# A change to a kernel

A Trainium2 kernel in raw Bass. Each change is traced through the code before it is run; then its result is given, and at the end why.

## The inputs

The reference program's inputs, by name, type and shape:

~~~text
x: float32 [4, 128, 128, 128]
L0_conv_ln0_g: float32 [128]
L0_conv_ln0_b: float32 [128]
L0_conv_ln1_g: float32 [128]
L0_conv_ln1_b: float32 [128]
L0_conv_ln2_g: float32 [128]
L0_conv_ln2_b: float32 [128]
L0_conv_W_out: float32 [128, 128]
L0_conv_W_whiten: float32 [128, 128]
L0_conv_W_key: float32 [512, 128]
L0_conv_W_recep: float32 [128, 128]
L0_conv_W_value: float32 [128, 512]
L0_ffn_router_w: float32 [128, 8]
L0_ffn_router_b: float32 [8]
L0_ffn_expert_w: float32 [8, 128, 128]
L0_ffn_expert_b: float32 [8, 128]
~~~

## The kernel

This version passes the check below.

~~~python
from contextlib import ExitStack
import concourse.bass as bass
from concourse import mybir
P = 128
TILES = 4
TOKENS = TILES * P
SLOTS = 2
UNROLL = 4
ACT = mybir.ActivationFunctionType
ALU = mybir.AluOpType
F32 = mybir.dt.float32
F32R = mybir.dt.float32r
U32 = mybir.dt.uint32
EPS_CHANNEL = 1e-6
EPS = 1e-5
DEPTH = 7
FIRST_LOOPED = 9
X, T0, T1, X1 = range(4)
Z3_TURN, Z2_TURN = 0, 1
SCALAR_TILE = 1
BLOCK = 32
PAIRS = 3
TANH_BLOCK = 1
def metaformer_layer(
    nc: bass.Bass,
    x: bass.AP,
    ln0_g: bass.AP,
    ln0_b: bass.AP,
    ln1_g: bass.AP,
    ln1_b: bass.AP,
    ln2_g: bass.AP,
    ln2_b: bass.AP,
    w_out_t: bass.AP,
    w_whiten: bass.AP,
    w_key_t: bass.AP,
    w_recep_t: bass.AP,
    w_value_t: bass.AP,
    router_w: bass.AP,
    router_b: bass.AP,
    expert_w: bass.AP,
    expert_b: bass.AP,
    identity: bass.AP,
    out: bass.AP,
):
    B, C, H, W = x.shape
    HID = w_key_t.shape[1]
    HB = HID // P
    E = router_w.shape[1]
    HALF = E // 2
    PER_IMAGE = H * W // TOKENS
    GROUPS = B * PER_IMAGE
    CHUNKS = 2 * TILES
    VECTOR_TILES = [t for t in range(TILES) if t != SCALAR_TILE]
    VECTORS = TILES - 1
    QUADS = P // BLOCK
    assert C == P and H * W % TOKENS == 0 and HALF * P == TOKENS and HB == 4 and E == 8
    ROUNDS = (GROUPS - 3 - FIRST_LOOPED) // UNROLL
    last_looped = FIRST_LOOPED + ROUNDS * UNROLL
    swapped = {GROUPS - 3: GROUPS - 2, GROUPS - 2: GROUPS - 3}
    x_groups = x.rearrange("b c h w -> b c (h w)").rearrange("b c (n t) -> c b n t", t=TOKENS)
    out_groups = out.rearrange("b c h w -> b c (h w)").rearrange("b c (n t) -> c b n t", t=TOKENS)
    with ExitStack() as ctx:
        def sb(name, shape, dt=F32):
            return ctx.enter_context(nc.sbuf_tensor(name, shape, dt))
        def sem(name):
            return ctx.enter_context(nc.semaphore(name))
        psum = ctx.enter_context(nc.psum_tensor("psum", [P, 8 * TOKENS], F32))
        bank = [psum[:, i * TOKENS:(i + 1) * TOKENS] for i in range(8)]
        turn_a, att, value, turn_b = bank[0], bank[1], bank[2], bank[7]
        hidden = [bank[3], bank[4], bank[5], bank[6]]
        expert_means, rout_means = (bank[2], bank[6]), bank[7][:, 0:router_w.shape[1]]
        expert_pairs = [psum[:, i * TOKENS:(i + 2) * TOKENS] for i in (3, 5, 1)]
        def tiled(t):
            return t[:].rearrange("p (t c) -> p t c", t=TILES)
        ident = sb("ident", [P, P])
        over_c = sb("over_c", [P, P])
        less_over_c = sb("less_over_c", [P, P])
        minus_half = sb("minus_half", [P, 3, TILES])
        eps_rows = sb("eps_rows", [P, 4, TILES])
        expert_ids = sb("expert_ids", [P, 2, E])
        g0_row = sb("g0_row", [P, C])
        b0_row = sb("b0_row", [P, C])
        cols = sb("cols", [P, 5])
        g1_col, b1_col, g2_col, b2_col, b2_less_g2 = (cols[:, i:i + 1] for i in range(5))
        wout = sb("wout", [P, C])
        wvalue = sb("wvalue", [P, HB, C])
        mix_hi = sb("mix_hi", [P, HID], F32R)
        mix_lo = sb("mix_lo", [P, HID], F32R)
        exp_hi = sb("exp_hi", [P, E * C], F32R)
        exp_lo = sb("exp_lo", [P, E * C], F32R)
        rout_parts = sb("rout_parts", [P, 2, BLOCK], F32R)
        whiten = sb("whiten", [P, C])
        keyrecep = sb("keyrecep", [P, HID + C])
        raw_exp = sb("raw_exp", [P, E * C])
        raw_rout = sb("raw_rout", [P, E])
        exp_bias = sb("exp_bias", [1, E * C])
        rout_bias = sb("rout_bias", [1, E])
        merged = sb("merged", [P, HID + C])
        scaled = sb("scaled", [P, HID + C])
        full = sb("full", [P, HID + C])
        full_exp = sb("full_exp", [P, E * C])
        full_rout = sb("full_rout", [P, E])
        x_in = sb("x_in", [P, SLOTS, TOKENS])
        x_tok = sb("x_tok", [P, UNROLL, TILES, C])
        bn = sb("bn", [P, 4, TILES // 2, 6])
        var_eps = sb("var_eps", [P, 4, TILES])
        neg_mean = sb("neg_mean", [P, 4, TILES])
        rstd = sb("rstd", [P, 4, TILES])
        shift = sb("shift", [P, 4, TILES])
        centred = sb("centred", [P, TILES, C])
        t0 = sb("t0", [P, SLOTS, TILES, C])
        z1 = sb("z1", [P, TILES, C])
        silu = sb("silu", [P, TOKENS])
        t1 = sb("t1", [P, UNROLL, TILES, C])
        z2 = sb("z2", [P, TILES, C])
        z2_full = sb("z2_full", [P, TOKENS])
        z2_hi = sb("z2_hi", [P, TOKENS], F32R)
        z2_lo = sb("z2_lo", [P, TOKENS], F32R)
        relu = sb("relu", [P, HB, TOKENS])
        squared = sb("squared", [P, HB, TOKENS])
        gate_tanh = sb("gate_tanh", [P, TOKENS])
        gated_kv = sb("gated_kv", [P, TOKENS])
        x1 = sb("x1", [P, UNROLL, TILES, C])
        z3 = sb("z3", [P, TILES, C])
        z3_hi = sb("z3_hi", [P, TOKENS], F32R)
        z3_lo = sb("z3_lo", [P, TOKENS], F32R)
        logits = sb("logits", [P, TILES, BLOCK])
        top_logit = sb("top_logit", [P, TILES, 8])
        top_index = sb("top_index", [P, TILES, 8], U32)
        top_id = sb("top_id", [P, TILES, 2])
        logit_gap = sb("logit_gap", [P, TILES])
        gap_tanh = sb("gap_tanh", [P, TILES])
        top_prob = sb("top_prob", [P, TILES, 2])
        one_hot = sb("one_hot", [P, TILES, 2, E])
        gates = sb("gates", [P, TILES, E])
        weighted = sb("weighted", [P, UNROLL, E, TOKENS])
        paced = sb("paced", [P, 3, UNROLL])
        y_out = sb("y_out", [P, SLOTS, TOKENS])
        ident_loaded, rows_loaded, mix_loaded, experts_loaded = (
            sem(n) for n in ("ident_loaded", "rows_loaded", "mix_loaded", "experts_loaded"))
        fills_ready, constants_ready = sem("fills_ready"), sem("constants_ready")
        merged_done, mix_means_done, expert_means_done = (
            sem(n) for n in ("merged_done", "mix_means_done", "expert_means_done"))
        rows_doubled, b2_less_g2_ready, merged_ready, scaled_ready = (
            sem(n) for n in ("rows_doubled", "b2_less_g2_ready", "merged_ready", "scaled_ready"))
        full_ready, weights_hi_ready, weights_split = (sem(n) for n in ("full_ready", "weights_hi_ready", "weights_split"))
        x_loaded = [sem(f"x_loaded{i}") for i in range(SLOTS)]
        y_stored = [sem(f"y_stored{i}") for i in range(SLOTS)]
        z1_turned, z2_turned, z3_turned = (sem(n) for n in ("z1_turned", "z2_turned", "z3_turned"))
        att_done, recep_done, value_done, router_done = (
            sem(n) for n in ("att_done", "recep_done", "value_done", "router_done"))
        last_y_turned, last_y_ready = sem("last_y_turned"), sem("last_y_ready")
        key_done = sem("key_done")
        experts_done = sem("experts_done")
        x_tok_ready, z1_ready, silu_ready, z2_ready, z2_hi_ready = (
            sem(n) for n in ("x_tok_ready", "z1_ready", "silu_ready", "z2_ready", "z2_hi_ready"))
        z2_full_ready = sem("z2_full_ready")
        relu_ready, squared_ready = sem("relu_ready"), sem("squared_ready")
        gate_ready, z3_ready, z3_hi_ready, gap_tanh_ready, y_ready = (
            sem(n) for n in ("gate_ready", "z3_ready", "z3_hi_ready", "gap_tanh_ready", "y_ready"))
        weighted_scalar_ready = sem("weighted_scalar_ready")
        bn_ready, var_eps_ready = sem("bn_ready"), sem("var_eps_ready")
        bn_x1_ready, var_x1_ready = sem("bn_x1_ready"), sem("var_x1_ready")
        centred_ready, t0_ready, t1_ready, z2_lo_ready = (
            sem(n) for n in ("centred_ready", "t0_ready", "t1_ready", "z2_lo_ready"))
        gated_kv_ready, x1_ready, z3_lo_ready = (sem(n) for n in ("gated_kv_ready", "x1_ready", "z3_lo_ready"))
        logits_ready = sem("logits_ready")
        top_logit_ready, top_index_ready, logit_gap_ready, top_id_ready, top_prob_ready, one_hot_ready, one_hot_weighted, gates_ready = (
            sem(n) for n in ("top_logit_ready", "top_index_ready", "logit_gap_ready", "top_id_ready", "top_prob_ready",
                             "one_hot_ready", "one_hot_weighted", "gates_ready"))
        weighted_ready = sem("weighted_ready")
        rstd_t_ready, shift_t_ready = sem("rstd_t_ready"), sem("shift_t_ready")
        rstd_x1_ready, shift_x1_ready = sem("rstd_x1_ready"), sem("shift_x1_ready")
        carried_ready = sem("carried_ready")
        halves_added, quarters_added, experts_added = (
            sem(n) for n in ("halves_added", "quarters_added", "experts_added"))
        y_sum_ready = sem("y_sum_ready")
        def y_group(place):
            return swapped.get(place, place) if isinstance(place, int) else place
        def direct(g):
            return isinstance(g, int) and g >= GROUPS - 2
        def count(g, per=1, extra=0):
            return (g + 1) * per + extra
        def live(g):
            return 0 <= g < GROUPS if isinstance(g, int) else True
        def wait_for(eng, semaphore, g, per=1, extra=0):
            if live(g):
                eng.wait_ge(semaphore, count(g, per, extra))
        def wait_first(eng, *choices):
            for semaphore, g, per, extra in choices:
                if live(g):
                    eng.wait_ge(semaphore, count(g, per, extra))
                    return
        def wait_weighted(eng, g, t):
            if t == SCALAR_TILE:
                eng.wait_ge(weighted_scalar_ready, count(g))
            else:
                eng.wait_ge(weighted_ready, count(g - 1, VECTORS, VECTOR_TILES.index(t) + 1))
        def quad(t, i):
            return t[i * BLOCK:(i + 1) * BLOCK, :].rearrange("r (j n) -> r j n", j=QUADS)
        def quad_of(groups, g, i):
            image = groups[:, g // PER_IMAGE, g % PER_IMAGE, :]
            return image[:, i * P:(i + 1) * P].rearrange("(j r) n -> r j n", r=BLOCK)
        def block_order(t):
            return t.rearrange("p (j t a) -> p t j a", j=QUADS, t=TILES)
        def tokens_of(t, j):
            return t[:].rearrange("c (t j r) -> c j t r", t=TILES, j=QUADS)[:, j]
        def lasts(place):
            return sum(direct(y_group(i)) for i in range(place + 1))
        def y_count(place):
            return place + 1 - lasts(place) if isinstance(place, int) else count(place)
        def statistics_rows(s):
            rows = [row for row, g in ((X, s + 1), (T0, s), (T1, s - 1)) if live(g)]
            return (rows[0], rows[-1] + 1) if rows else None
        def run_steps(eng, step, prepare={}):
            for s in range(FIRST_LOOPED):
                if s in prepare:
                    prepare[s]()
                step(s, s % UNROLL)
            with nc.Fori(0, ROUNDS, engines=(eng.engine,), hint_back_edge=True, head_slot={eng.engine: 0}) as turn:
                for i in range(UNROLL):
                    step(turn * UNROLL + FIRST_LOOPED + i, (FIRST_LOOPED + i) % UNROLL)
            for s in range(last_looped, GROUPS + DEPTH):
                step(s, s % UNROLL)
        block = ctx.enter_context(nc.Block())
        @block.sync
        def _(sp):
            def load(dst, source, loaded):
                sp.dma_start(dst, source).then_inc(loaded, 16)
            def load_x(g, k):
                wait_for(sp, x_tok_ready, g - 2)
                for i in range(QUADS):
                    sp.dma_start(quad(x_in[:, k, :], i), quad_of(x_groups, g, i)).then_inc(x_loaded[k], 16)
            load(ident[:], identity, ident_loaded)
            load_x(0, 0)
            load(g0_row[:], ln0_g.unsqueeze(0).to_broadcast([P, C]), rows_loaded)
            load(b0_row[:], ln0_b.unsqueeze(0).to_broadcast([P, C]), rows_loaded)
            load(wout[:], w_out_t, rows_loaded)
            load_x(1, 1)
            for i, column in enumerate((ln1_g, ln1_b, ln2_g, ln2_b)):
                load(cols[:, i:i + 1], column.unsqueeze(1), mix_loaded)
            load(whiten[:], w_whiten, mix_loaded)
            load(keyrecep[:, 0:HID], w_key_t, mix_loaded)
            load(keyrecep[:, HID:], w_recep_t, mix_loaded)
            load(raw_exp[:].rearrange("p (e c) -> p e c", e=E), expert_w.rearrange("e d c -> d e c"), experts_loaded)
            load(raw_rout[:], router_w, experts_loaded)
            load(exp_bias[:], expert_b.rearrange("e c -> (e c)").unsqueeze(0), experts_loaded)
            load(rout_bias[:], router_b.unsqueeze(0), experts_loaded)
            load(wvalue[:], w_value_t.rearrange("(j p) c -> p j c", p=P), experts_loaded)
            def step(s, q):
                k = q % SLOTS
                if live(s + 3):
                    load_x(s + 3, 1 - k)
                place = s - 7
                if live(place):
                    g = y_group(place)
                    if direct(g):
                        sp.wait_ge(last_y_ready, lasts(place))
                        for i in range(QUADS):
                            rows = slice(i * BLOCK, (i + 1) * BLOCK)
                            sp.dma_start(out_groups[rows, g // PER_IMAGE, g % PER_IMAGE, :], y_out[rows, 1 - k, :]).then_inc(y_stored[1 - k], 16)
                    else:
                        sp.wait_ge(y_ready, y_count(place))
                        for i in range(QUADS):
                            sp.dma_start(quad_of(out_groups, g, i), quad(y_out[:, 1 - k, :], i)).then_inc(y_stored[1 - k], 16)
            load_x(2, 0)
            run_steps(sp, step)
            for k in range(SLOTS):
                sp.wait_ge(y_stored[k], 64 * ((GROUPS + 1 - k) // 2))
        @block.tensor
        def _(pe):
            def split_product(dst, lhs_hi, lhs_lo, rhs_hi, rhs_lo):
                pe.matmul(dst, lhs_hi, rhs_hi, start=True, stop=False)
                pe.matmul(dst, lhs_hi, rhs_lo, start=False, stop=False)
                return pe.matmul(dst, lhs_lo, rhs_hi, start=False, stop=True)
            def prepare_experts():
                pe.wait_ge(experts_loaded, 16 * EXPERT_LOADS)
                pe.wait_ge(t1_ready, 1)
                for h, means in enumerate(expert_means):
                    part = slice(h * TOKENS, (h + 1) * TOKENS)
                    pe.matmul(means[:], less_over_c[:], raw_exp[:, part], start=True, stop=False)
                    pe.matmul(means[:], over_c[0:1, :], exp_bias[:, part], start=False, stop=True)
                pe.matmul(rout_means, less_over_c[:], raw_rout[:], start=True, stop=False)
                pe.matmul(rout_means, over_c[0:1, :], rout_bias[:], start=False, stop=True).then_inc(expert_means_done, 1)
            def prepare_mix():
                pe.wait_ge(mix_loaded, 16 * MIX_LOADS)
                pe.wait_ge(fills_ready, 1)
                pe.matmul(bank[3][:], whiten[:], keyrecep[:, 0:HID], start=True, stop=True)
                pe.matmul(bank[4][:, 0:C], whiten[:], keyrecep[:, HID:], start=True, stop=True).then_inc(merged_done, 1)
                prepare_experts()
                pe.wait_ge(scaled_ready, 1)
                pe.matmul(bank[5][:], over_c[:], scaled[:, 0:HID], start=True, stop=True)
                pe.matmul(bank[0][:, 0:C], over_c[:], scaled[:, HID:], start=True, stop=True).then_inc(mix_means_done, 1)
                pe.wait_ge(weights_split, 1)
                pe.wait_ge(full_ready, 2)
            def await_experts():
                pe.wait_ge(weights_split, 2)
            def turn(dst, src_tile, done):
                for i in range(TILES):
                    last = pe.transpose(dst[:, i * P:(i + 1) * P], src_tile(i), ident[:])
                last.then_inc(done, 1)
            def turn_sum(dst, slot, done):
                for e in range(E + 1):
                    for i in range(TILES):
                        tok = slice(i * P, (i + 1) * P)
                        last = pe.matmul(dst[:, tok], weighted[:, slot, e, tok] if e < E else x1[:, slot, i, :], ident[:],
                                         is_transpose=True, start=(e == 0 and i == 0), stop=(e == E), skip_group_check=True)
                last.then_inc(done, 1)
            def step(s, q):
                k = q % SLOTS
                g = s - 3
                if live(g):
                    wait_for(pe, squared_ready, g, HB)
                    if live(s - 5):
                        wait_weighted(pe, s - 5, 2)
                    else:
                        wait_for(pe, gated_kv_ready, s - 4)
                for t in range(TILES):
                    g = s - 3
                    if live(g):
                        for j in range(HB):
                            last = pe.matmul(value[:, t * C:(t + 1) * C], squared[:, j, t * P:(t + 1) * P], wvalue[:, j, :],
                                             start=(j == 0), stop=(j == HB - 1))
                        if t == TILES - 1:
                            last.then_inc(value_done, 1)
                    g = s - 4
                    if t == Z3_TURN and live(g):
                        wait_for(pe, z3_ready, g)
                        wait_for(pe, silu_ready, s - 2)
                        turn(turn_b, lambda t: z3[:, t, :], z3_turned)
                    g = s - 2
                    if t == Z2_TURN and live(g):
                        wait_for(pe, z2_ready, g)
                        wait_for(pe, gate_ready, s - 3)
                        turn(turn_a, lambda t: z2[:, t, :], z2_turned)
                g = s - 4
                if live(g):
                    wait_for(pe, z3_lo_ready, g)
                    if live(s - 5):
                        wait_weighted(pe, s - 5, 3)
                    else:
                        wait_for(pe, relu_ready, s - 3, HB)
                    for n, (part, moving) in enumerate(((0, z3_hi), (1, z3_hi), (0, z3_lo))):
                        for j in range(QUADS):
                            last = pe.matmul(hidden[1][j * BLOCK:(j + 1) * BLOCK, 0:P], rout_parts[:, part, :].bitcast(F32), tokens_of(moving, j).bitcast(F32),
                                             start=(n == 0), stop=(n == 2), tile_position=(0, j * BLOCK))
                    last.then_inc(router_done, 1)
                g = s - 1
                if live(g):
                    wait_for(pe, z1_ready, g)
                    wait_first(pe, (z3_lo_ready, s - 4, 1, 0), (silu_ready, s - 2, 1, 0))
                    turn(turn_b, lambda t: z1[:, t, :], z1_turned)
                wait_for(pe, z2_lo_ready, s - 2)
                for j in range(HB):
                    g = s - 2
                    if live(g):
                        if j == 1:
                            wait_first(pe, (logits_ready, s - 4, 1, 0), (relu_ready, s - 3, HB, 0))
                        elif live(s - 5):
                            wait_weighted(pe, s - 5, 3 if j == 0 else 1)
                        else:
                            wait_for(pe, relu_ready, s - 3, HB)
                        cut = slice(j * P, (j + 1) * P)
                        split_product(hidden[j][:], mix_hi[:, cut], mix_lo[:, cut], z2_hi[:], z2_lo[:]).then_inc(key_done, 1)
                g = s - 1
                if live(g):
                    wait_for(pe, silu_ready, g)
                    if isinstance(g, int) and g == 0:
                        pe.wait_ge(rows_doubled, 1)
                    if live(s - 5):
                        wait_weighted(pe, s - 5, 2)
                    else:
                        wait_for(pe, t1_ready, s - 2)
                    for t in range(TILES):
                        last = pe.matmul(att[:, t * C:(t + 1) * C], silu[:, t * P:(t + 1) * P], wout[:], start=True, stop=True)
                    last.then_inc(att_done, 1)
                g = s - 2
                if live(g):
                    wait_for(pe, z2_full_ready, g)
                    for t in range(TILES):
                        tok = slice(t * P, (t + 1) * P)
                        last = pe.matmul(turn_a[:, t * C:(t + 1) * C], z2_full[:, tok], full[:, HID:], start=True, stop=True)
                    last.then_inc(recep_done, 1)
                place = s - 7
                g = y_group(place)
                if live(place) and direct(g):
                    wait_weighted(pe, g, SCALAR_TILE)
                    wait_weighted(pe, g, TILES - 1)
                    pe.wait_ge(z3_lo_ready, count(GROUPS - 1))
                    if lasts(place) > 1:
                        pe.wait_ge(last_y_ready, lasts(place) - 1)
                    turn_sum(turn_b, g % UNROLL, last_y_turned)
                g = s - 4
                if live(g):
                    for c in range(CHUNKS):
                        t, h = divmod(c, 2)
                        if c == 1:
                            wait_first(pe, (relu_ready, s - 2, HB, c + 1 - HB), (logits_ready, g, 1, 0))
                        elif c < HB:
                            if live(s - 2):
                                wait_for(pe, relu_ready, s - 2, HB, c + 1 - HB)
                            elif c == 0:
                                wait_weighted(pe, g - 1, 3)
                            else:
                                wait_weighted(pe, g - 1, 1)
                        elif c == 4:
                            if live(s - 1):
                                wait_for(pe, t1_ready, s - 1)
                            else:
                                wait_weighted(pe, g - 1, 2)
                        elif c == 5:
                            if live(s - 3):
                                wait_for(pe, gated_kv_ready, s - 3)
                            else:
                                wait_weighted(pe, g - 1, 2)
                        elif c >= 2 * PAIRS:
                            wait_weighted(pe, g, t - PAIRS)
                        tok, cut = slice(t * P, (t + 1) * P), slice(h * TOKENS, (h + 1) * TOKENS)
                        split_product(expert_pairs[t % PAIRS][:, cut], z3_hi[:, tok], z3_lo[:, tok], exp_hi[:, cut], exp_lo[:, cut]
                                      ).then_inc(experts_done, 1)
            pe.wait_ge(ident_loaded, 16)
            run_steps(pe, step, {2: prepare_mix, 4: await_experts})
        @block.scalar
        def _(act):
            def normalise(dst, src, row, ready):
                for t in range(TILES):
                    last = act.activation(dst[:, t, :], src[:, t, :], ACT.Identity,
                                          bias=shift[:, row, t:t + 1], scale=rstd[:, row, t:t + 1])
                last.then_inc(ready, 1)
            def step(s, q):
                k = q % SLOTS
                g = s - 4
                if live(g):
                    wait_for(act, z3_turned, g)
                    wait_for(act, experts_done, g - 1, CHUNKS)
                    act.activation(z3_hi[:], turn_b[:], ACT.Identity, bias=1.0).then_inc(z3_hi_ready, 1)
                g = s - 2
                if live(g):
                    wait_for(act, z2_turned, g)
                    wait_for(act, recep_done, g - 1)
                    act.activation(z2_hi[:], turn_a[:], ACT.Identity, bias=1.0).then_inc(z2_hi_ready, 1)
                g = s - 1
                if live(g):
                    act.wait_ge(shift_t_ready, count(g))
                    wait_for(act, z1_turned, g - 1)
                    normalise(z1, t0[:, 1 - k], T0, z1_ready)
                g = s - 2
                if live(g):
                    wait_for(act, z2_lo_ready, g)
                    act.activation(z2_full[:], turn_a[:], ACT.Identity, bias=1.0).then_inc(z2_full_ready, 1)
                g = s - 1
                if live(g):
                    wait_for(act, z1_turned, g)
                    wait_for(act, att_done, g - 1)
                    act.activation(silu[:], turn_b[:], ACT.Silu, bias=b1_col, scale=g1_col).then_inc(silu_ready, 1)
                for j in range(HB + 1):
                    g = s - 2
                    if live(g):
                        if j < HB:
                            act.wait_ge(key_done, count(g - 1, HB, j + 1))
                            act.activation(relu[:, j, :], hidden[j][:], ACT.Relu).then_inc(relu_ready, 1)
                        if j == 1:
                            wait_for(act, value_done, g - 1)
                        if j > 0:
                            act.wait_ge(relu_ready, count(g - 1, HB, j))
                            act.activation(squared[:, j - 1, :], relu[:, j - 1, :], ACT.Square).then_inc(squared_ready, 1)
                    g = s - 4
                    if j == TANH_BLOCK and live(g):
                        wait_for(act, logit_gap_ready, g)
                        act.activation(gap_tanh[:], logit_gap[:], ACT.Tanh, scale=0.5).then_inc(gap_tanh_ready, 1)
                g = s - 2
                if live(g):
                    wait_for(act, recep_done, g)
                    wait_for(act, gated_kv_ready, g - 1)
                    act.activation(gate_tanh[:], turn_a[:], ACT.Tanh, scale=0.5).then_inc(gate_ready, 1)
                place = s - 7
                if live(place) and direct(y_group(place)):
                    act.wait_ge(last_y_turned, lasts(place))
                    act.wait_ge(y_stored[1 - k], load_count(place - 2, 1 - k))
                    act.activation(y_out[:, 1 - k, :].rearrange("c (i t a) -> c t i a", i=QUADS, t=TILES),
                                   turn_b[:].rearrange("c (t i a) -> c t i a", i=QUADS, t=TILES), ACT.Copy).then_inc(last_y_ready, 1)
                g = s - 3
                if live(g):
                    act.wait_ge(shift_x1_ready, count(g))
                    wait_for(act, z3_turned, g - 1)
                    normalise(z3, x1[:, (q - 3) % UNROLL], X1, z3_ready)
                g = s - 4
                if live(g):
                    wait_for(act, gates_ready, g)
                    wait_for(act, y_ready, g - UNROLL)
                    t = SCALAR_TILE
                    act.wait_ge(experts_done, count(g - 1, CHUNKS, 2 * t + 2))
                    for e in range(E):
                        last = act.activation(weighted[:, q, e, t * C:(t + 1) * C], expert_pairs[t % PAIRS][:, e * C:(e + 1) * C], ACT.Copy,
                                              scale=gates[:, t, e:e + 1])
                    last.then_inc(weighted_scalar_ready, 1)
                g = s - 1
                if live(g):
                    act.wait_ge(shift_t_ready, count(s))
                    wait_for(act, z2_turned, g - 1)
                    normalise(z2, t1[:, (q - 1) % UNROLL], T1, z2_ready)
            act.wait_ge(mix_loaded, 16 * MIX_LOADS)
            run_steps(act, step)
        @block.vector
        def _(dve):
            def prepare_rows():
                dve.wait_ge(rows_loaded, 16 * ROW_LOADS)
                dve.tensor_scalar(g0_row[:], g0_row[:], 2.0 * (1.0 + EPS) ** -0.5, None, ALU.mult)
                dve.tensor_scalar(b0_row[:], b0_row[:], 2.0, None, ALU.mult)
                dve.tensor_scalar(wout[:], wout[:], 2.0, None, ALU.mult).then_inc(rows_doubled, 1)
                dve.wait_ge(rows_doubled, 1)
                dve.wait_ge(constants_ready, 1)
            def prepare_mix():
                dve.wait_ge(mix_loaded, 16 * MIX_LOADS)
                dve.tensor_tensor(b2_less_g2, b2_col, g2_col, ALU.subtract).then_inc(b2_less_g2_ready, 1)
                dve.wait_ge(merged_done, 1)
                dve.tensor_copy(merged[:, 0:HID], bank[3][:])
                dve.tensor_copy(merged[:, HID:], bank[4][:, 0:C]).then_inc(merged_ready, 1)
                dve.wait_ge(b2_less_g2_ready, 1)
                dve.wait_ge(merged_ready, 1)
                dve.tensor_scalar(scaled[:], merged[:], b2_less_g2, None, ALU.mult).then_inc(scaled_ready, 1)
                dve.wait_ge(mix_means_done, 1)
                dve.scalar_tensor_tensor(full[:, 0:HID], merged[:, 0:HID], g2_col, bank[5][:], ALU.mult, ALU.add)
                dve.scalar_tensor_tensor(full[:, HID:HID + C], merged[:, HID:], g2_col, bank[0][:, 0:C], ALU.mult, ALU.add
                                         ).then_inc(full_ready, 1)
                dve.wait_ge(full_ready, 1)
                dve.tensor_copy(mix_hi[:], full[:, 0:HID]).then_inc(weights_hi_ready, 1)
                dve.wait_ge(weights_hi_ready, 1)
                dve.tensor_tensor(mix_lo[:], full[:, 0:HID], mix_hi[:].bitcast(F32), ALU.subtract).then_inc(weights_split, 1)
                dve.wait_ge(expert_means_done, 1)
                for h, means in enumerate(expert_means):
                    part = slice(h * TOKENS, (h + 1) * TOKENS)
                    dve.tensor_tensor(full_exp[:, part], means[:], raw_exp[:, part], ALU.add)
                dve.tensor_tensor(full_rout[:], rout_means, raw_rout[:], ALU.add).then_inc(full_ready, 1)
            def prepare_experts():
                dve.wait_ge(full_ready, 2)
                dve.wait_ge(weights_split, 1)
                dve.tensor_copy(exp_hi[:], full_exp[:])
                dve.tensor_copy(rout_parts[:, 0, 0:E], full_rout[:]).then_inc(weights_hi_ready, 1)
                dve.wait_ge(weights_hi_ready, 2)
                dve.tensor_tensor(exp_lo[:], full_exp[:], exp_hi[:].bitcast(F32), ALU.subtract)
                dve.tensor_tensor(rout_parts[:, 1, 0:E], full_rout[:], rout_parts[:, 0, 0:E].bitcast(F32), ALU.subtract
                                  ).then_inc(weights_split, 1)
            def pair_statistics(src, row, pairs=range(TILES // 2)):
                for i in pairs:
                    last = dve.bn_stats(bn[:, row, i, :], src[:, 2 * i:2 * i + 2, :].rearrange("p j c -> p c j"))
                return last
            moments = bn[:].rearrange("p r i (j f) -> p r (i j) f", j=2)
            def moments_to_rows(rows, done):
                dve.tensor_scalar(neg_mean[:, rows], moments[:, rows, :, 1], -1.0, None, ALU.mult)
                dve.scalar_tensor_tensor(var_eps[:, rows], moments[:, rows, :, 2], 1.0 / C, eps_rows[:, rows], ALU.mult, ALU.add
                                         ).then_inc(done, 1)
            def turn_x(g, q, k):
                dve.wait_ge(x_loaded[k], load_count(g, k))
                wait_for(dve, carried_ready, g - UNROLL, 16)
                dve.transpose(x_tok[:, q].rearrange("p t (j r) -> p t j r", r=BLOCK), block_order(x_in[:, k, :])).then_inc(x_tok_ready, 1)
            def make_centred(g, q):
                dve.wait_ge(rstd_t_ready, count(g))
                for t in range(TILES):
                    last = dve.scalar_tensor_tensor(centred[:, t, :], x_tok[:, q, t, :], neg_mean[:, X, t:t + 1], g0_row[:],
                                                    ALU.add, ALU.mult)
                last.then_inc(centred_ready, 1)
            def prepare_first():
                turn_x(0, 0, 0)
                prepare_rows()
                dve.wait_ge(x_tok_ready, 1)
                pair_statistics(x_tok[:, 0], X).then_inc(bn_ready, 1)
                dve.wait_ge(bn_ready, 1)
                moments_to_rows(slice(X, X + 1), var_eps_ready)
                turn_x(1, 1, 1)
                make_centred(0, 0)
                dve.wait_ge(x_tok_ready, 2)
                pair_statistics(x_tok[:, 1], X)
            def step(s, q):
                k = q % SLOTS
                if live(s):
                    dve.wait_ge(centred_ready, count(s))
                    for t in range(TILES):
                        last = dve.scalar_tensor_tensor(t0[:, k, t, :], centred[:, t, :], rstd[:, X, t:t + 1], b0_row[:],
                                                        ALU.mult, ALU.add)
                    last.then_inc(t0_ready, 1)
                if live(s - 4):
                    wait_for(dve, z3_hi_ready, s - 4)
                    dve.scalar_tensor_tensor(z3_lo[:], turn_b[:], 1.0, z3_hi[:].bitcast(F32), ALU.add, ALU.subtract
                                             ).then_inc(z3_lo_ready, 1)
                if live(s - 2):
                    wait_for(dve, z2_hi_ready, s - 2)
                    dve.scalar_tensor_tensor(z2_lo[:], turn_a[:], 1.0, z2_hi[:].bitcast(F32), ALU.add, ALU.subtract
                                             ).then_inc(z2_lo_ready, 1)
                if live(s - 3):
                    wait_for(dve, value_done, s - 3)
                    if not live(s - 2):
                        wait_for(dve, gate_ready, s - 3)
                    dve.scalar_tensor_tensor(gated_kv[:], gate_tanh[:], 1.0, value[:], ALU.add, ALU.mult
                                             ).then_inc(gated_kv_ready, 1)
                if live(s - 4):
                    wait_for(dve, router_done, s - 4)
                    dve.transpose(logits[:].rearrange("p t e -> p (t e)"), hidden[1][:, 0:P]).then_inc(logits_ready, 1)
                if live(s - 3):
                    dve.wait_ge(gated_kv_ready, count(s - 3))
                    wait_for(dve, carried_ready, s - 3, 16)
                    wait_for(dve, y_sum_ready, s - 7, 16)
                    dve.tensor_tensor(x1[:, (q - 3) % UNROLL], tiled(gated_kv), t1[:, (q - 3) % UNROLL], ALU.add).then_inc(x1_ready, 1)
                wait_for(dve, logits_ready, s - 4)
                if live(s):
                    dve.wait_ge(t0_ready, count(s))
                    last_bn = pair_statistics(t0[:, k], T0)
                if live(s - 4):
                    for t in range(TILES):
                        last = dve.max(top_logit[:, t, :], logits[:, t, 0:E])
                    last.then_inc(top_logit_ready, 1)
                if live(s - 3):
                    dve.wait_ge(x1_ready, count(s - 3))
                    pair_statistics(x1[:, (q - 3) % UNROLL], X1, range(1))
                if live(s - 4):
                    dve.wait_ge(top_logit_ready, count(s - 4))
                    dve.tensor_tensor(logit_gap[:], top_logit[:, :, 1], top_logit[:, :, 0], ALU.subtract).then_inc(logit_gap_ready, 1)
                if live(s - 3):
                    pair_statistics(x1[:, (q - 3) % UNROLL], X1, range(1, TILES // 2)).then_inc(bn_x1_ready, 1)
                if live(s - 4):
                    for t in range(TILES):
                        last = dve.max_index(top_index[:, t, :], top_logit[:, t, :], logits[:, t, 0:E])
                    last.then_inc(top_index_ready, 1)
                if live(s - 3):
                    dve.wait_ge(bn_x1_ready, count(s - 3))
                    wait_for(dve, shift_x1_ready, s - 4)
                    moments_to_rows(slice(X1, X1 + 1), var_x1_ready)
                if live(s - 4):
                    dve.wait_ge(top_index_ready, count(s - 4))
                    dve.tensor_copy(top_id[:], top_index[:, :, 0:2]).then_inc(top_id_ready, 1)
                    wait_for(dve, gap_tanh_ready, s - 4)
                    dve.tensor_scalar(top_prob[:, :, 0], gap_tanh[:], -0.5, 0.5, ALU.mult, ALU.add)
                    dve.tensor_scalar(top_prob[:, :, 1], gap_tanh[:], 0.5, 0.5, ALU.mult, ALU.add).then_inc(top_prob_ready, 1)
                    dve.wait_ge(top_id_ready, count(s - 4))
                    for j in range(2):
                        last = dve.tensor_tensor(one_hot[:, :, j, :], expert_ids[:, 0:1, :].to_broadcast([P, TILES, E]),
                                                 top_id[:, :, j:j + 1].to_broadcast([P, TILES, E]), ALU.is_equal)
                    last.then_inc(one_hot_ready, 1)
                if live(s - 1):
                    wait_for(dve, att_done, s - 1)
                    dve.tensor_tensor(t1[:, (q - 1) % UNROLL], tiled(att), t0[:, 1 - k], ALU.add).then_inc(t1_ready, 1)
                if live(s - 4):
                    dve.wait_ge(top_prob_ready, count(s - 4))
                    dve.wait_ge(one_hot_ready, count(s - 4))
                    dve.tensor_tensor(one_hot[:], one_hot[:], top_prob[:].unsqueeze(3).to_broadcast([P, TILES, 2, E]), ALU.mult
                                      ).then_inc(one_hot_weighted, 1)
                if live(s - 1):
                    dve.wait_ge(t1_ready, count(s - 1))
                    last_bn = pair_statistics(t1[:, (q - 1) % UNROLL], T1)
                rows = statistics_rows(s)
                if rows:
                    last_bn.then_inc(bn_ready, 1)
                if live(s - 4):
                    dve.wait_ge(one_hot_weighted, count(s - 4))
                    dve.tensor_tensor(gates[:], one_hot[:, :, 0, :], one_hot[:, :, 1, :], ALU.add).then_inc(gates_ready, 1)
                if rows:
                    dve.wait_ge(bn_ready, count(s + 1))
                    if not isinstance(s, int) or s > 0:
                        dve.wait_ge(shift_t_ready, count(s - 1))
                    moments_to_rows(slice(*rows), var_eps_ready)
                def weigh(t):
                    dve.wait_ge(experts_done, count(s - 5, CHUNKS, 2 * t + 2))
                    dve.tensor_tensor(weighted[:, q, :, t * C:(t + 1) * C], expert_pairs[t % PAIRS].rearrange("p (e c) -> p e c", e=E),
                                      gates[:, t, :].unsqueeze(2).to_broadcast([P, E, C]), ALU.mult).then_inc(weighted_ready, 1)
                place = s - 7
                if live(place) and not direct(y_group(place)):
                    g = y_group(place)
                    slot = g % UNROLL if isinstance(g, int) else (q - 7) % UNROLL
                    wait_for(dve, y_sum_ready, g, 16)
                    if live(place - 2):
                        dve.wait_ge(y_stored[1 - k], load_count(place - 2, 1 - k))
                    dve.transpose(block_order(y_out[:, 1 - k, :]), weighted[:, slot, 0].rearrange("p (t j r) -> p t j r", t=TILES, r=BLOCK)
                                  ).then_inc(y_ready, 1)
                if live(s - 4):
                    dve.wait_ge(gates_ready, count(s - 4))
                    weigh(0)
                if live(s + 2):
                    turn_x(s + 2, (q + 2) % UNROLL, k)
                    dve.wait_ge(x_tok_ready, count(s + 2))
                    pair_statistics(x_tok[:, (q + 2) % UNROLL], X)
                if live(s - 4):
                    weigh(2)
                    weigh(3)
                if live(s + 1):
                    make_centred(s + 1, (q + 1) % UNROLL)
            run_steps(dve, step, {0: prepare_first, 2: prepare_mix, 3: prepare_experts})
        @block.gpsimd
        def _(pool):
            pool.memset(over_c[:], 1.0 / C)
            pool.memset(less_over_c[:], -1.0 / C).then_inc(fills_ready, 1)
            for e in range(E):
                pool.memset(expert_ids[:, :, e:e + 1], float(e))
            for row, eps in ((X, EPS * EPS_CHANNEL / (1.0 + EPS)), (T1, 4 * EPS), (T0, 4 * EPS), (X1, EPS)):
                pool.memset(eps_rows[:, row, :], eps)
            pool.memset(rout_parts[:].bitcast(F32), 0.0)
            pool.memset(minus_half[:], -0.5).then_inc(constants_ready, 1)
            pool.wait_ge(constants_ready, 1)
            def step(s, q):
                k = q % SLOTS
                def add_halves(slot, n, done):
                    pool.dma_start(weighted[:, slot, 0:n].rearrange("p e t -> p (e t)"),
                                   weighted[:, slot, n:2 * n].rearrange("p e t -> p (e t)"), accum_op=ALU.add).then_inc(done, 16)
                def add_tokens(dst, src, done):
                    pool.dma_start(dst, src, accum_op=ALU.add).then_inc(done, 16)
                if live(s - 5) and not direct(s - 5):
                    wait_weighted(pool, s - 5, SCALAR_TILE)
                    wait_weighted(pool, s - 5, TILES - 1)
                    pool.tensor_tensor(paced[:, 0, q:q + 1], minus_half[:, 0, 0:1], minus_half[:, 0, 0:1], ALU.add)
                    add_halves((q - 5) % UNROLL, 4, halves_added)
                if live(s - 2):
                    wait_for(pool, z2_ready, s - 2)
                    if live(s + 1):
                        wait_for(pool, x_tok_ready, s + 1)
                    else:
                        wait_for(pool, carried_ready, s - 3, 16)
                if not direct(s - 6):
                    wait_for(pool, quarters_added, s - 6, 16)
                if live(s - 2) or live(s - 6):
                    pool.tensor_tensor(paced[:, 1, q:q + 1], minus_half[:, 0, 0:1], minus_half[:, 0, 0:1], ALU.add)
                if live(s - 2):
                    slot = (q - 2) % UNROLL
                    add_tokens(t1[:, slot].rearrange("p t c -> p (t c)"), x_tok[:, slot].rearrange("p t c -> p (t c)"), carried_ready)
                if live(s - 6) and not direct(s - 6):
                    add_halves((q - 6) % UNROLL, 1, experts_added)
                if live(s - 3):
                    wait_for(pool, var_x1_ready, s - 3)
                    wait_for(pool, z3_ready, s - 4)
                    pool.tensor_tensor(rstd[:, X1], var_eps[:, X1], minus_half[:, 0], ALU.pow).then_inc(rstd_x1_ready, 1)
                    wait_for(pool, rstd_x1_ready, s - 3)
                    pool.tensor_tensor(shift[:, X1], neg_mean[:, X1], rstd[:, X1], ALU.mult).then_inc(shift_x1_ready, 1)
                if live(s - 6) and not direct(s - 6):
                    wait_for(pool, experts_added, s - 6, 16)
                    wait_for(pool, y_sum_ready, s - 7, 16)
                    pool.tensor_tensor(paced[:, 2, q:q + 1], minus_half[:, 0, 0:1], minus_half[:, 0, 0:1], ALU.add)
                    slot = (q - 6) % UNROLL
                    add_tokens(weighted[:, slot, 0], x1[:, slot].rearrange("p t c -> p (t c)"), y_sum_ready)
                if statistics_rows(s):
                    pool.wait_ge(var_eps_ready, count(s + 1))
                if not direct(s - 5):
                    wait_for(pool, halves_added, s - 5, 16)
                if live(s) or live(s - 1):
                    lo, hi = (X if live(s + 1) else T0 if live(s) else T1), (T1 if live(s - 1) else T0) + 1
                    wait_for(pool, z1_ready, s - 1)
                    wait_for(pool, z2_ready, s - 2)
                    wait_for(pool, t0_ready, s)
                    pool.tensor_tensor(rstd[:, lo:hi], var_eps[:, lo:hi], minus_half[:, 0:hi - lo], ALU.pow).then_inc(rstd_t_ready, 1)
                    rows = slice(max(lo, T0), hi)
                    pool.wait_ge(rstd_t_ready, count(s + 1))
                    pool.tensor_tensor(shift[:, rows], neg_mean[:, rows], rstd[:, rows], ALU.mult).then_inc(shift_t_ready, 1)
                if live(s - 5) and not direct(s - 5):
                    add_halves((q - 5) % UNROLL, 2, quarters_added)
            pool.wait_ge(var_eps_ready, 1)
            pool.tensor_tensor(rstd[:, X], var_eps[:, X], minus_half[:, 0], ALU.pow).then_inc(rstd_t_ready, 1)
            run_steps(pool, step)
ROW_LOADS, MIX_LOADS, EXPERT_LOADS = 3, 7, 5
def load_count(g, k):
    return (g // 2 + 1) * 64 if isinstance(g, int) else (g - k + 2) * 32
def kernel(**inputs):
    import numpy as np
    import concourse.bacc as bacc
    from concourse.bass_utils import run_bass_kernel_spmd
    p = "L0_conv_"
    arrays = {
        "x": inputs["x"],
        "ln0_g": inputs[p + "ln0_g"], "ln0_b": inputs[p + "ln0_b"],
        "ln1_g": inputs[p + "ln1_g"], "ln1_b": inputs[p + "ln1_b"],
        "ln2_g": inputs[p + "ln2_g"], "ln2_b": inputs[p + "ln2_b"],
        "w_out_t": np.asarray(inputs[p + "W_out"]).T,
        "w_whiten": inputs[p + "W_whiten"],
        "w_key_t": np.asarray(inputs[p + "W_key"]).T,
        "w_recep_t": np.asarray(inputs[p + "W_recep"]).T,
        "w_value_t": np.asarray(inputs[p + "W_value"]).T,
        "router_w": inputs["L0_ffn_router_w"], "router_b": inputs["L0_ffn_router_b"],
        "expert_w": inputs["L0_ffn_expert_w"], "expert_b": inputs["L0_ffn_expert_b"],
        "identity": np.eye(P, dtype=np.float32),
    }
    arrays = {f"in_{n}": np.ascontiguousarray(a) for n, a in arrays.items()}
    nc = bacc.Bacc("TRN2", target_bir_lowering=False, num_devices=1)
    args = [nc.dram_tensor(n, a.shape, mybir.dt.from_np(a.dtype), kind="ExternalInput").ap() for n, a in arrays.items()]
    args.append(nc.dram_tensor("out", arrays["in_x"].shape, F32, kind="ExternalOutput").ap())
    metaformer_layer(nc, *args)
    result = run_bass_kernel_spmd(nc, [arrays], core_ids=[0])
    return result.results[0]["out"]
~~~

## The check

Each version is built for the chip and then run in the instruction-level simulator with its race detector on. The run must end, and the outputs must be finite and agree with the reference within bounds. A version can fail by a data race, a semaphore race, a deadlock, NaN or inf, wrong values, a read of memory that it has not written, or a refusal by the build. The simulator fills memory that was never written with NaN and refuses most reads of bytes that still belong to an earlier tile.

## Change 1, to the kernel above

~~~diff
--- before.py
+++ after.py
@@ -88,7 +88,6 @@
         mix_lo = sb("mix_lo", [P, HID], F32R)
         exp_hi = sb("exp_hi", [P, E * C], F32R)
         exp_lo = sb("exp_lo", [P, E * C], F32R)
-        rout_parts = sb("rout_parts", [P, 2, BLOCK], F32R)
         whiten = sb("whiten", [P, C])
         keyrecep = sb("keyrecep", [P, HID + C])
         raw_exp = sb("raw_exp", [P, E * C])
@@ -99,7 +98,7 @@
         scaled = sb("scaled", [P, HID + C])
         full = sb("full", [P, HID + C])
         full_exp = sb("full_exp", [P, E * C])
-        full_rout = sb("full_rout", [P, E])
+        full_rout = sb("full_rout", [P, BLOCK])
         x_in = sb("x_in", [P, SLOTS, TOKENS])
         x_tok = sb("x_tok", [P, UNROLL, TILES, C])
         bn = sb("bn", [P, 4, TILES // 2, 6])
@@ -122,6 +121,7 @@
         gated_kv = sb("gated_kv", [P, TOKENS])
         x1 = sb("x1", [P, UNROLL, TILES, C])
         z3 = sb("z3", [P, TILES, C])
+        z3_full = sb("z3_full", [P, TOKENS])
         z3_hi = sb("z3_hi", [P, TOKENS], F32R)
         z3_lo = sb("z3_lo", [P, TOKENS], F32R)
         logits = sb("logits", [P, TILES, BLOCK])
@@ -154,7 +154,7 @@
         experts_done = sem("experts_done")
         x_tok_ready, z1_ready, silu_ready, z2_ready, z2_hi_ready = (
             sem(n) for n in ("x_tok_ready", "z1_ready", "silu_ready", "z2_ready", "z2_hi_ready"))
-        z2_full_ready = sem("z2_full_ready")
+        z2_full_ready, z3_full_ready = sem("z2_full_ready"), sem("z3_full_ready")
         relu_ready, squared_ready = sem("relu_ready"), sem("squared_ready")
         gate_ready, z3_ready, z3_hi_ready, gap_tanh_ready, y_ready = (
             sem(n) for n in ("gate_ready", "z3_ready", "z3_hi_ready", "gap_tanh_ready", "y_ready"))
@@ -335,15 +335,14 @@
                         turn(turn_a, lambda t: z2[:, t, :], z2_turned)
                 g = s - 4
                 if live(g):
-                    wait_for(pe, z3_lo_ready, g)
+                    wait_for(pe, z3_full_ready, g)
                     if live(s - 5):
                         wait_weighted(pe, s - 5, 3)
                     else:
                         wait_for(pe, relu_ready, s - 3, HB)
-                    for n, (part, moving) in enumerate(((0, z3_hi), (1, z3_hi), (0, z3_lo))):
-                        for j in range(QUADS):
-                            last = pe.matmul(hidden[1][j * BLOCK:(j + 1) * BLOCK, 0:P], rout_parts[:, part, :].bitcast(F32), tokens_of(moving, j).bitcast(F32),
-                                             start=(n == 0), stop=(n == 2), tile_position=(0, j * BLOCK))
+                    for j in range(QUADS):
+                        last = pe.matmul(hidden[1][j * BLOCK:(j + 1) * BLOCK, 0:P], full_rout[:], tokens_of(z3_full, j),
+                                         start=True, stop=True, tile_position=(0, j * BLOCK))
                     last.then_inc(router_done, 1)
                 g = s - 1
                 if live(g):
@@ -392,6 +391,7 @@
                     turn_sum(turn_b, g % UNROLL, last_y_turned)
                 g = s - 4
                 if live(g):
+                    wait_for(pe, z3_lo_ready, g)
                     for c in range(CHUNKS):
                         t, h = divmod(c, 2)
                         if c == 1:
@@ -434,6 +434,8 @@
                     wait_for(act, z3_turned, g)
                     wait_for(act, experts_done, g - 1, CHUNKS)
                     act.activation(z3_hi[:], turn_b[:], ACT.Identity, bias=1.0).then_inc(z3_hi_ready, 1)
+                    wait_for(act, router_done, g - 1)
+                    act.activation(z3_full[:], turn_b[:], ACT.Identity, bias=1.0).then_inc(z3_full_ready, 1)
                 g = s - 2
                 if live(g):
                     wait_for(act, z2_turned, g)
@@ -531,16 +533,13 @@
                 for h, means in enumerate(expert_means):
                     part = slice(h * TOKENS, (h + 1) * TOKENS)
                     dve.tensor_tensor(full_exp[:, part], means[:], raw_exp[:, part], ALU.add)
-                dve.tensor_tensor(full_rout[:], rout_means, raw_rout[:], ALU.add).then_inc(full_ready, 1)
+                dve.tensor_tensor(full_rout[:, 0:E], rout_means, raw_rout[:], ALU.add).then_inc(full_ready, 1)
             def prepare_experts():
                 dve.wait_ge(full_ready, 2)
                 dve.wait_ge(weights_split, 1)
-                dve.tensor_copy(exp_hi[:], full_exp[:])
-                dve.tensor_copy(rout_parts[:, 0, 0:E], full_rout[:]).then_inc(weights_hi_ready, 1)
+                dve.tensor_copy(exp_hi[:], full_exp[:]).then_inc(weights_hi_ready, 1)
                 dve.wait_ge(weights_hi_ready, 2)
-                dve.tensor_tensor(exp_lo[:], full_exp[:], exp_hi[:].bitcast(F32), ALU.subtract)
-                dve.tensor_tensor(rout_parts[:, 1, 0:E], full_rout[:], rout_parts[:, 0, 0:E].bitcast(F32), ALU.subtract
-                                  ).then_inc(weights_split, 1)
+                dve.tensor_tensor(exp_lo[:], full_exp[:], exp_hi[:].bitcast(F32), ALU.subtract).then_inc(weights_split, 1)
             def pair_statistics(src, row, pairs=range(TILES // 2)):
                 for i in pairs:
                     last = dve.bn_stats(bn[:, row, i, :], src[:, 2 * i:2 * i + 2, :].rearrange("p j c -> p c j"))
@@ -581,6 +580,7 @@
                     last.then_inc(t0_ready, 1)
                 if live(s - 4):
                     wait_for(dve, z3_hi_ready, s - 4)
+                    wait_for(dve, z3_full_ready, s - 4)
                     dve.scalar_tensor_tensor(z3_lo[:], turn_b[:], 1.0, z3_hi[:].bitcast(F32), ALU.add, ALU.subtract
                                              ).then_inc(z3_lo_ready, 1)
                 if live(s - 2):
@@ -692,7 +692,7 @@
                 pool.memset(expert_ids[:, :, e:e + 1], float(e))
             for row, eps in ((X, EPS * EPS_CHANNEL / (1.0 + EPS)), (T1, 4 * EPS), (T0, 4 * EPS), (X1, EPS)):
                 pool.memset(eps_rows[:, row, :], eps)
-            pool.memset(rout_parts[:].bitcast(F32), 0.0)
+            pool.memset(full_rout[:], 0.0)
             pool.memset(minus_half[:], -0.5).then_inc(constants_ready, 1)
             pool.wait_ge(constants_ready, 1)
             def step(s, q):
~~~

### Trace

1. Inventory, in diff order.
- `rout_parts` [P,2,32] F32R is deleted; `full_rout` grows from [P,8] to [P,32] F32; `z3_full` [P,512] F32 is added.
- Semaphore `z3_full_ready` is added.
- PE router: waits `z3_full_ready` instead of `z3_lo_ready`; four matmuls `full_rout` × `tokens_of(z3_full, j)` into bank 4, columns 0:128, instead of twelve.
- PE experts: gains `wait_for(pe, z3_lo_ready, g)`.
- ACT: after `z3_hi`, waits `router_done` for g-1, then writes `z3_full` from `turn_b` (bank 7).
- DVE preparation: writes `full_rout[:, 0:E]`; the two `rout_parts` writes go, and their increments move to the `exp_hi` and `exp_lo` instructions.
- DVE step: one more wait before `z3_lo`.
- Pool: the memset target becomes `full_rout`.

2. Names and space. The old users of `rout_parts` were the PE loop, two DVE writes and one memset; all four are changed. SBUF growth per partition is 2048 + 96 - 256 = 1888 bytes. The large buffers are `weighted` 65536, five of 8192 (`x_tok`, `t1`, `relu`, `squared`, `x1`) and the rest; all tensors sum to 186100 before and 187988 after. The Trainium skill's SBUF page gives about 208 KiB usable, 212992 bytes. This closes with room. One more semaphore leaves the total below the 256 on the core, of which some are reserved.

3. Who writes all 32 columns of `full_rout`? `pool.memset(full_rout[:], 0.0)` writes columns 0:32, then `minus_half` is filled with `.then_inc(constants_ready, 1)`. DVE's overwrite of 0:8 is in `prepare_mix` (before step 2), after `prepare_rows` ran `dve.wait_ge(constants_ready, 1)`. So zeros come first and weights second. Could the DVE write race a memset that precedes the incrementing one? Both write full tiles on the same cores' own partitions, each core taking instructions in sequence, and completion of the last memset needs every core to have reached and drained it. Columns 8:31 stay zero and finite.

4. PE's first read of `full_rout`: step 4, g=0. `prepare_mix` on PE holds `pe.wait_ge(full_ready, 2)`. The increments of `full_ready` are 1 from `full[:, HID:HID + C]` and 2 from `full_rout[:, 0:E]`. DVE had already observed `constants_ready`, so the memset is also before the PE read. `await_experts` before step 4 adds `weights_split` 2. Nothing writes `full_rout` later. Closed.

5. Counts after the moved increments. `weights_hi_ready`: 1 from `mix_hi`, 2 from `exp_hi`; DVE waits for 2. `weights_split`: 1 from `mix_lo`, 2 from `exp_lo`; PE waits for 2. `exp_lo` reads `exp_hi` after the wait for 2. `full_exp` was written in two halves before the `full_rout` instruction whose increment DVE awaits; DVE is strict FIFO and the increment follows both writes. Values unchanged.

6. Operand legality. The stationary operand is F32 [128,32]; the moving one is F32 [128,4,32], 128 columns in token order t·128 + j·32 + r, as before through the bitcast. The output is 32 partitions at j·32 with `tile_position=(0, j * BLOCK)`, so the column tile equals the start partition and K=128 starts at row 0. Do four `start=True` groups in one bank clear each other? The PSUM page of the Trainium skill limits the cleared bits to the bank × written quadrants, and each j owns one quadrant with a single matmul. No partial sum exists to lose. ACT writes `z3_full` into SBUF from PSUM with bias 1.0, the same form as `z2_full`.

7. ACT against `z3_full`'s old readers. At s=4, g=0: `router_done` for -1 is not live, so no wait, and no previous reader. At s=5, g=1: `router_done` >= 1, incremented by PE in step 4. In the loop, s=9+i, g=s-4, the wait is for g, which PE supplied in step s-1. On the last live g=GROUPS-1, the wait is GROUPS-1. Is there a cycle? ACT has already passed `wait_for(act, experts_done, g - 1, CHUNKS)` one instruction earlier, and PE issues those experts after the router of the same group. The new wait can never be the later one.

8. Bank 7 readers. ACT reads `turn_b` for `z3_hi`, increments, then reads it again for `z3_full`. Without a further wait DVE would read bank 7 in the same quadrants at the same time, a collision. DVE has `wait_for(dve, z3_full_ready, s - 4)` before `z3_lo`. While `live(s - 1)` holds, ACT's next bank 7 read is the silu one, after `z1_turned` for s-1, and that PE turn waits `z3_lo_ready` first. Closed.

9. Who may overwrite bank 7 while `z3_full` reads it? The z1 turn in step s uses `wait_first(pe, (z3_lo_ready, s - 4, 1, 0), ...)`; `z3_lo_ready` follows `z3_full_ready` on DVE. In the tail, where z1 is no longer live, the next z3 turn is in step s+1, after PE's new `wait_for(pe, z3_lo_ready, g)` ahead of step s's experts. `turn_sum` into bank 7 waits `z3_lo_ready` at count(GROUPS-1). No open path.

10. The router now starts before `z3_lo` is finished; did that wait guard bank 4 as well? At s=4, `relu_ready` >= 8 (g=1, HB=4) means `hidden[1]` of group 1 was read. From s=5 on, `wait_weighted(pe, s - 5, 3)`: tile 3 uses pair 0, banks 3 and 4, and its DVE read is complete. The previous logits transpose is earlier in DVE's queue than that read, and PE also waited `logits_ready` before expert c=1. ACT's weighting of tile 1 reads banks 5 and 6. Bank 4 is free without help from `z3_lo_ready`. Afterwards, key j=1 waits `logits_ready` for s-4 when it writes bank 4.

11. `z3_hi` and `z3_lo` for the experts. PE reads them only in the expert products, behind the added `z3_lo_ready` wait; DVE incremented it after seeing `z3_hi_ready`. ACT's next `z3_hi` write waits `experts_done` of g-1, all 8, so PE has seen `z3_lo_ready` and DVE's read of `z3_hi` is finished. DVE's next `z3_lo` write waits on ACT, which waited on those experts. Closed.

12. Progress at step 4: PE turns z3 in the value loop (t=0), ACT at its step head writes `z3_hi` and `z3_full` without needing the router of that step, PE's router runs, DVE takes `z3_lo` and later the transpose after `router_done`. At s=GROUPS+3, the last group, the same chain holds; expert waits there are unchanged. At later steps neither router nor `z3_full` is live. `z3_full_ready` has one incrementer and monotone waits.

13. Values. The old logits were hi·hi + lo·hi + hi·lo, dropping lo·lo; the new ones are the fp32 product of `z3`+1 with the folded weights, the same form as the `z2_full` × `full` product. The router bias still enters through `rout_means`, since every z3+1 column carries the constant. Top-two choices should not move beyond rounding.

14. Weighing. No race, cycle, unwritten read or illegal operand was found. The riskiest new access is ACT's second read of bank 7 for `z3_full`, next to DVE's read of the same bank; `wait_for(dve, z3_full_ready, s - 4)` closes it, and `z3_lo_ready` carries the order on to PE. The forecast is that the version passes.

Verdict before the run: it passes the check (chance of passing: 93 in 100).

### Result

The version passed the check. It also gave the right result on a Trainium2 chip.

## Why change 1 passed

A near version failed with a data race:

~~~text
RaceCondition: Single-core race (core 0)
READ(z3_lo) without proper synchronization with prior op WRITE(z3_lo) which is DVE instruction #5984, but this READ is only synchronized with DVE instructions through #5983.
Prior Instruction I-4724 : DVE TensorScalarPtr wait:S[z3_full_ready]>=127 out=[dt.float32r@z3_lo_set:[[512, 128], [1, 512]]] in=[dt.float32@psum_set+3584:[[4096, 128], [1, 512]], 1, dt.float32@z3_hi_set:[[512, 128], [1, 512]]] op0=AluOpType.add reverse0=False op1=AluOpType.subtract reverse1=False apply_transpose=False is_tensor_scalar_addr=False is_scalar_tensor_tensor=True is_tensor_tensor_scan=False negate_second_output=False  update:S[z3_lo_ready]++1
[cut]
~~~

From that version to this one:

~~~diff
--- before.py
+++ after.py
@@ -392,4 +392,5 @@
                 g = s - 4
                 if live(g):
+                    wait_for(pe, z3_lo_ready, g)
                     for c in range(CHUNKS):
                         t, h = divmod(c, 2)
~~~

The weakest place is PE's first expert product. Its third matmul reads `z3_lo`, and this change took `z3_lo_ready` away from the router. `wait_for(pe, z3_lo_ready, g)` before the chunk loop restores the order.

In the near version that line is absent. While `live(s - 1)` holds, the z1 turn's `wait_first` waits `z3_lo_ready` for s-4. One step later, `wait_for(pe, z2_lo_ready, s - 2)` still covers the read, because DVE writes `z2_lo` after `z3_lo`. Once s-2 is not live, both are gone. Then c=0 has only `wait_weighted(pe, g - 1, 3)`, a group too old, and `z3_full_ready`, which DVE's write itself waits for. At c=1 `logits_ready` for g would cover, since DVE's transpose follows its `z3_lo` write.

The message fits: the prior write waits `z3_full_ready` >= 127, so g=126 and s=130. If GROUPS is 128 (inferred, not printed), that is the first step with s-2 not live. The printed part of the message does not name the reading instruction; it is likely the third matmul of c=0. It says the reader is synchronised through #5983, one short of #5984.

The rule, from the message, is that a cross-engine read needs a wait, direct or through other engines, reaching the producer's own instruction, or a later compute instruction or drain in the producer's queue. The earlier kernel had that wait before the router. The passing chip run agrees with the simulator.

The trace in hindsight. Step 11 decided it: the experts read `z3_lo` "behind the added `z3_lo_ready` wait". One clause is false: step 12 says that at s=GROUPS+3 the "expert waits there are unchanged", but the added `z3_lo_ready` wait is live there, and in the tail it is the wait that covers c=0. The other steps hold. Step 2's sums recount to 186100 and 187988 bytes. Step 14 ranked the second bank 7 read as riskiest; the near run shows the expert read of `z3_lo` also depends wholly on one line, in the tail. The pass settles the doubts of steps 8 and 9 on bank 7, of step 10 on bank 4, and of step 13 on the logits' accuracy. No step rested on left-out lines.

To carry over. When a change moves one consumer from one semaphore to another, look for later instructions on that engine that relied on the old wait, and test the drain steps, where `live(...)` switches off other waits that covered them.
